# A change to a kernel

A Trainium2 kernel in raw Bass. Each change is traced through the code before it is run; then its result is given, and at the end why.

## The inputs

From the reference program:

~~~python
kernel_name = 'mk_flamingo_gated_d4_seqx_r8_059d29'
~~~

The reference program's inputs, by name, type and shape:

~~~text
x: float32 [16, 128, 128]
ctx_1024: float32 [16, 128, 128]
mask_BxS2_bk0: bool [16, 128]
mask_BxSxS2_ik1: int32 [16, 128, 128]
g_xattn: float32 [4]
g_ffn: float32 [4]
L0_xattn_wq: float32 [128, 128]
L0_xattn_wk: float32 [128, 128]
L0_xattn_wv: float32 [128, 128]
L0_xattn_wo: float32 [128, 128]
L0_ffn_router_w: float32 [8, 128]
L0_ffn_router_b: float32 [8]
L0_ffn_expert_w: float32 [8, 128, 128]
L0_ffn_expert_b: float32 [8, 128]
L1_xattn_Wq: float32 [1024, 128]
L1_xattn_Wk: float32 [1024, 128]
L1_xattn_Wv: float32 [1024, 128]
L1_xattn_Wu: float32 [128, 1024]
L1_xattn_bu: float32 [128]
L1_xattn_qn_w: float32 [64]
L1_xattn_qn_b: float32 [64]
L1_xattn_kn_w: float32 [64]
L1_xattn_kn_b: float32 [64]
L1_ffn_Wr: float32 [128, 8]
L1_ffn_br: float32 [8]
L1_ffn_W_up: float32 [4, 128, 341]
L1_ffn_b_up: float32 [4, 341]
L1_ffn_W_down: float32 [8, 341, 128]
L1_ffn_b_down: float32 [8, 128]
L2_xattn_Wq: float32 [128, 1024]
L2_xattn_Wkv: float32 [128, 2048]
L2_xattn_Wout: float32 [1024, 128]
L2_xattn_b_out: float32 [128]
L2_ffn_gate_w1: float32 [128, 128]
L2_ffn_gate_b1: float32 [128]
L2_ffn_gate_w2: float32 [8, 128]
L2_ffn_gate_b2: float32 [8]
L2_ffn_W1: float32 [512, 128]
L2_ffn_b1: float32 [512]
L2_ffn_W2: float32 [128, 512]
L2_ffn_b2: float32 [128]
L2_ffn_TW1: float32 [8, 512, 128]
L2_ffn_Tb1: float32 [8, 512]
L2_ffn_TW2: float32 [8, 128, 512]
L2_ffn_Tb2: float32 [8, 128]
L3_xattn_gamma: float32 [128]
L3_xattn_beta: float32 [128]
L3_ffn_Wq: float32 [128, 128]
L3_ffn_Wk: float32 [128, 128]
L3_ffn_Wv: float32 [128, 128]
L3_ffn_Wo: float32 [128, 128]
L3_ffn_bo: float32 [128]
L3_ffn_Wr: float32 [128, 8]
L3_ffn_We1: float32 [8, 128, 512]
L3_ffn_be1: float32 [8, 512]
L3_ffn_We2: float32 [8, 512, 128]
L3_ffn_be2: float32 [8, 128]
L3_ffn_ln1_g: float32 [128]
L3_ffn_ln1_b: float32 [128]
L3_ffn_ln2_g: float32 [128]
L3_ffn_ln2_b: float32 [128]
~~~

## The kernel

This version passes the check below. Parts that the changes do not touch are left out, as marked.

~~~python
from contextlib import ExitStack
import numpy as np
import concourse.bass as bass
from concourse import mybir
F32 = mybir.dt.float32
I32 = mybir.dt.int32
U32 = mybir.dt.uint32
U8 = mybir.dt.uint8
BF16 = mybir.dt.bfloat16
ALU = mybir.AluOpType
ACT = mybir.ActivationFunctionType
AX = mybir.AxisListType
B, S, D = 16, 128, 128
H = 16
# ... lines 15 to 19 left out
def await_count(engine, semaphore, count):
    engine.wait_ge(semaphore, count)
    if not isinstance(count, int):
        engine.nop(nofuse=True)
class Item:
    def __init__(self, turn, offset, unroll, total):
        self.turn, self.offset, self.unroll = turn, offset, unroll
        self.number = turn * unroll + offset
        self.alive = not isinstance(turn, int) or 0 <= self.number < total
# ... lines 29 to 39 left out
    def part(self, parts):
        return self.turn * (self.unroll // parts) + self.offset // parts, self.offset % parts
    def older_than(self, k):
        return not isinstance(self.turn, int) or self.number >= k
def sweep(engine, total, unroll, depth, body, rolled=True):
    head = min(-(-(depth + max(2, unroll)) // unroll) * unroll, total) if rolled else total
    def step(turn, phase):
        body(lambda lag: Item(turn, phase - lag, unroll, total))
    for n in range(head):
        step(n // unroll, n % unroll)
    if total > head:
        with engine.Fori(head // unroll, total // unroll) as turn:
            for phase in range(unroll):
                step(turn, phase)
    for n in range(total, total + depth):
        step(n // unroll, n % unroll)
# ... lines 56 to 141 left out
def stage_correlation(nc, k):
    with ExitStack() as ctx:
        sem = lambda what: nc.alloc_semaphore(f"cor_{what}")
        sb = lambda what, shape, dt=F32: ctx.enter_context(nc.sbuf_tensor(f"cor_{what}", shape, dt))
# ... lines 146 to 153 left out
        inverted, corr_kept = sem("inverted"), sem("corr_kept")
        maxed, indexed, gathered = sem("maxed"), sem("indexed"), sem("gathered")
        with nc.Block(no_gpsimd_drain=True) as block:
# ... lines 157 to 162 left out
            def _(pool):
                pool.wait_ge(k.loaded["ctx"], 16)
                def body(at):
# ... lines 166 to 173 left out
            def _(pe):
                pe.wait_ge(k.loaded["dft"], 16)
                pe.wait_ge(k.loaded["w0"], 16)
                def body(at):
# ... lines 178 to 199 left out
                    if b.alive:
# ... lines 201 to 207 left out
                        last.then_inc(inverted, 1)
                sweep(pe, B, 2, 2, body)
            @block.scalar
            def _(act):
                def body(at):
# ... lines 213 to 227 left out
                    if b.alive:
                        n, p = b.number, b.slot(2)
                        await_count(act, inverted, n + 1)
# ... lines 231 to 235 left out
            def _(dve):
                def body(at):
                    b = at(0)
                    if b.alive:
                        n, p = b.number, b.slot(2)
                        await_count(dve, keys_kept, n + 1)
                        if b.older_than(2):
                            await_count(dve, inverted, n - 1)
# ... lines 244 to 262 left out
        rows = sb("rows", [128, B * 8])
# ... lines 264 to 297 left out
        y_done, updated, summed = sem("y_done"), sem("updated"), sem("summed")
        v_bank, mix_bank, g_bank, y_bank = k.ps[0:2], k.ps[2:4], k.ps[4:6], k.ps[6:8]
        QUADS = B // 4
        with nc.Block(no_gpsimd_drain=True) as block:
            @block.tensor
            def _(pe):
# ... lines 304 to 319 left out
                for q in range(QUADS):
# ... lines 321 to 336 left out
                    last.then_inc(y_done, 1)
            @block.scalar
            def _(act):
                def keep_products(q):
# ... lines 341 to 346 left out
                    if q >= 2:
                        act.wait_ge(y_done, q - 1)
                    act.activation(g[:, p, :], g_bank[p][:, :], ACT.Copy).then_inc(g_kept, 1)
                keep_products(0)
                for q in range(QUADS):
                    p = q % 2
                    act.wait_ge(mix_turned, q + 1)
                    if q >= 2:
                        act.wait_ge(y_done, q - 1)
# ... lines 356 to 361 left out
            def _(dve):
                def mixing(q):
                    if q >= 2:
                        dve.wait_ge(mix_turned, q - 1)
                    dve.tensor_tensor(mix[:, q % 2, :].rearrange("p (b h c) -> p b h c", b=4, c=8),
                                      k.hmask.unsqueeze(1).unsqueeze(3).to_broadcast([128, 4, H, 8]),
                                      rows[:, q * 32:(q + 1) * 32].rearrange("p (b c) -> p b c", c=8)
                                      .unsqueeze(2).to_broadcast([128, 4, H, 8]), ALU.mult).then_inc(mixed, 1)
                mixing(0)
                mixing(1)
                for q in range(QUADS):
# ... lines 373 to 375 left out
                    dve.wait_ge(y_done, q + 1)
# ... lines 377 to 414 left out
def router_softmax(nc, k, name):
    with ExitStack() as ctx:
        top = ctx.enter_context(nc.sbuf_tensor(f"{name}_top", [128, B], F32))
        chain, shifted, exped = (nc.alloc_semaphore(f"{name}_{what}")
# ... lines 419 to 422 left out
        def _(dve):
# ... lines 424 to 429 left out
            dve.reciprocal(top[:, :], top[:, :]).then_inc(chain, 1)
# ... lines 431 to 436 left out
def gate_biases(nc, k, name):
    with ExitStack() as ctx:
        turned, kept, done = (nc.alloc_semaphore(f"{name}_gates_{what}") for what in ("turned", "kept", "done"))
# ... lines 440 to 491 left out
def add_experts_0(nc, k, moments):
    with ExitStack() as ctx:
# ... lines 494 to 499 left out
        means, meaned = ctx.enter_context(nc.sbuf_tensor("e0_means", [128, 2 * H], F32)), sem("meaned")
# ... lines 501 to 503 left out
        def _(pool):
            def body(at):
# ... lines 506 to 513 left out
        def _(pe):
            pe.wait_ge(k.loaded["w1"], 16)
            def body(at):
# ... lines 517 to 530 left out
        def _(dve):
            def body(at):
# ... lines 533 to 559 left out
def stage_head_attention(nc, k, name, wq, wk, wv, wo, bias_row, gate, qk_norm=None, key_mask=None):
    W = 64
    G = B * 4
# ... lines 563 to 569 left out
    with ExitStack() as ctx:
        sem = lambda what: nc.alloc_semaphore(f"{name}_{what}")
        sb = lambda what, shape, dt=F32: ctx.enter_context(nc.sbuf_tensor(f"{name}_{what}", shape, dt))
        xs, cs, cv = sb("xs", [128, 2, D]), sb("cs", [128, 2, D]), sb("cv", [128, 2, D])
        qT, kT = sb("qT", [128, 2, 8 * 128]), sb("kT", [128, 2, 8 * 128])
        va, oT = sb("va", [128, 2, H, W + 1]), sb("oT", [128, 2, 8 * 128])
        shifted, probs, pT = sb("shifted", [128, 2, 512]), sb("probs", [128, 2, 512]), sb("pT", [128, 2, 512])
        mx, rec, on = sb("mx", [128, 2, 4]), sb("rec", [128, 2, 4]), sb("on", [128, 2, 4, 2, W])
# ... lines 578 to 583 left out
        scored, maxed, subtracted, exped = sem("scored"), sem("maxed"), sem("subtracted"), sem("exped")
        p_turned, p_kept = sem("p_turned"), sem("p_kept")
        v_projected, v_kept, weighted = sem("v_projected"), sem("v_kept"), sem("weighted")
        inverted, o_normed, o_turned, o_kept = sem("inverted"), sem("o_normed"), sem("o_turned"), sem("o_kept")
        y_done = sem("y_done")
        norm = Norm(nc, ctx, name, k)
        score_bank, value_bank, qkt_bank, out_bank = [k.ps[0], k.ps[1]], k.ps[4], k.ps[6], k.ps[7]
        project_bank, turn_bank = ([k.ps[2], k.ps[3]], [k.ps[5]]) if qk_norm is not None else ([k.ps[5]], [k.ps[2], k.ps[3]])
# ... lines 592 to 594 left out
        def _(pool):
            pool.memset(va[:, :, :, W:W + 1], 1.0).then_inc(cleared, 1)
            def body(at):
# ... lines 598 to 608 left out
        def _(pe):
# ... lines 610 to 621 left out
            def values(i):
# ... lines 623 to 625 left out
                if i.older_than(1):
                    await_count(pe, o_normed, m)
# ... lines 628 to 631 left out
                last.then_inc(weighted, 1)
# ... lines 633 to 643 left out
            def turn_o(i, at):
                await_count(pe, o_normed, i.number + 2 - i.offset % 2)
# ... lines 646 to 651 left out
            def scores(i):
                m, (b, g), p = i.number, i.part(4), (i.offset // 4) % 2
                await_count(pe, qk_kept, 4 * b + (3 if g < 2 else 4))
                if i.older_than(2):
                    await_count(pe, subtracted, m)
# ... lines 657 to 662 left out
                for j in range(4):
                    at_pair = (2 * g + j) * 128
                    for a in range(2):
                        last = pe.matmul(score_bank[a][:, j * 128:(j + 1) * 128], qT[halves[a], p, at_pair:at_pair + 128],
                                         kT[halves[a], p, at_pair:at_pair + 128],
                                         start=key_mask is None, stop=key_mask is None or j == 3)
                        if j == 3:
                            last.then_inc(scored, 1)
            def output(i, at):
# ... lines 672 to 675 left out
                pe.matmul(y, k.ones[0:1, :], bias_row, start=True, stop=False)
                for j in range(8):
                    last = pe.matmul(y, oT[:, p, j * 128:(j + 1) * 128], wo[:, j * 128:(j + 1) * 128],
                                     start=False, stop=j == 7)
                last.then_inc(y_done, 1)
            def project_v(i, at):
                m, (b, g), p = i.number, i.part(4), (i.offset // 4) % 2
# ... lines 683 to 699 left out
            def project_qk(i):
                m, (b, g), p = i.number, i.part(4), (i.offset // 4) % 2
# ... lines 702 to 704 left out
                bank = project_bank[i.slot(projects)]
# ... lines 706 to 717 left out
            def body(at):
# ... lines 719 to 730 left out
                if at(lag["turn_x"]).ends_batch:
                    await_out_bank(at, ("turn_o", "out"))
                    norm.transpose(pe, batch_of(at(lag["turn_x"])), out_bank[:, 384:512])
# ... lines 734 to 737 left out
            sweep(pe, G, 8, depth, body, rolled=False)
        @block.scalar
        def _(act):
            act.preload_act_table_set(LOG_EXP)
            def square(i):
# ... lines 743 to 745 left out
                act.activation(sq[:, :], project_bank[i.slot(projects)][:, :], ACT.Square).then_inc(squared, 1)
            def keep_o(i):
                m, (b, g), p = i.number, i.part(4), (i.offset // 4) % 2
                await_count(act, o_turned, m + 1)
                if g == 0 and i.older_than(8):
                    await_count(act, y_done, b - 1)
                act.activation(oT[:, p, g * 256:(g + 1) * 256], out_bank[:, 0:256],
                               ACT.Copy).then_inc(o_kept, 1)
            def log_variance(i):
                v = ssq[:, i.slot(2), :]
                await_count(act, ssq_ready, i.number + 1)
                act.activation(v, v, ACT.Ln, bias=k.eps5[:, 0:1], scale=1.0 / W).then_inc(qk_logged, 1)
            def keep_qk(i):
                m, (b, g), p = i.number, i.part(4), (i.offset // 4) % 2
                await_count(act, qk_turned if qk_norm is not None else qk_projected, m + 1)
                bank = qkt_bank if qk_norm is not None else project_bank[i.slot(projects)]
                if g == 0 and i.older_than(8):
                    await_count(act, scored, 4 * b - 4)
                target = (qT if g < 2 else kT)[:, p, (g % 2) * 512:(g % 2) * 512 + 512]
# ... lines 765 to 775 left out
            def keep_p(i):
                m, p = i.number, i.slot(2)
                await_count(act, p_turned, m + 1)
                if i.older_than(2):
                    await_count(act, weighted, m - 1)
                act.activation(pT[:, p, :], turn_bank[i.slot(turns)][:, :], ACT.Copy).then_inc(p_kept, 1)
            def keep_v(i):
                m, (b, g), p = i.number, i.part(4), (i.offset // 4) % 2
                await_count(act, v_projected, m + 1)
                if g == 0 and i.older_than(8):
                    await_count(act, weighted, 4 * b - 4)
                if isinstance(m, int) and m < 4:
                    act.wait_ge(cleared, 1)
                act.activation(va[:, p, 4 * g:4 * g + 4, 0:W],
                               qkt_bank[:, 0:256].rearrange("p (h w) -> p h w", h=4),
                               ACT.Copy).then_inc(v_kept, 1)
            def exponentials(i):
                m, p = i.number, i.slot(2)
                await_count(act, subtracted, m + 1)
                if i.older_than(2):
                    await_count(act, p_turned, m - 1)
                act.activation(probs[:, p, :], shifted[:, p, :], ACT.Exp, scale=W ** -0.5).then_inc(exped, 1)
            def body(at):
                if at(lag["normalise"]).ends_batch:
                    norm.rstd(act, batch_of(at(lag["normalise"])))
# ... lines 801 to 816 left out
            sweep(act, G, 8, depth, body, rolled=False)
        @block.vector
        def _(dve):
            def head_sums(i):
# ... lines 821 to 823 left out
                dve.tensor_reduce(ssq[:, i.slot(2), :], sq[:, :].rearrange("p (h w) -> p h w", w=W), AX.X,
                                  ALU.add).then_inc(ssq_ready, 1)
            o = value_bank[:, 0:4 * (W + 1)].rearrange("p (h w) -> p h w", h=4)
            def invert_sums(i):
                m, p = i.number, i.slot(2)
                await_count(dve, weighted, m + 1)
                dve.reciprocal(rec[:, p, :], o[:, :, W:W + 1].rearrange("p h w -> p (h w)")).then_inc(inverted, 1)
            def normalise_o(i):
                m, p = i.number, i.slot(2)
                await_count(dve, inverted, m + 1)
                if i.older_than(4):
                    await_count(dve, o_turned, m - 2 - i.offset % 2)
                dve.tensor_tensor(on[:, i.offset // 2 % 2, :, i.offset % 2, :], o[:, :, 0:W],
                                  rec[:, p, :].unsqueeze(2).to_broadcast([128, 4, W]),
                                  ALU.mult).then_inc(o_normed, 1)
            def normalise_qk(i):
# ... lines 840 to 843 left out
                dve.tensor_tensor(qn[:, p, :].rearrange("p (h w) -> p h w", w=W),
                                  project_bank[i.slot(projects)][:, :].rearrange("p (h w) -> p h w", w=W),
                                  ssq[:, p, :].unsqueeze(2).to_broadcast([128, 8, W]),
                                  ALU.mult).then_inc(qk_normed, 1)
            def maxima(i):
                await_count(dve, scored, i.number + 1)
                dve.tensor_reduce(mx[:, i.slot(2), :], score_bank[i.slot(2)][:, :].rearrange("p (h s) -> p h s", h=4),
                                  AX.X, ALU.max).then_inc(maxed, 1)
            def subtract(i):
# ... lines 853 to 856 left out
                dve.tensor_tensor(shifted[:, p, :].rearrange("p (h s) -> p h s", h=4),
                                  score_bank[p][:, :].rearrange("p (h s) -> p h s", h=4),
                                  mx[:, p, :].unsqueeze(2).to_broadcast([128, 4, S]),
                                  ALU.subtract).then_inc(subtracted, 1)
            def body(at):
# ... lines 862 to 865 left out
                if at(lag["normalise"]).ends_batch:
                    norm.normalise(dve, batch_of(at(lag["normalise"])))
# ... lines 868 to 873 left out
                if at(lag["out"]).ends_batch:
                    b = batch_of(at(lag["out"]))
                    await_count(dve, y_done, b.number + 1)
                    norm.update(dve, b, out_bank[:, 256:384], k.tg[:, gate:gate + 1])
                if at(lag["turn_x"]).ends_batch:
                    norm.keep(dve, batch_of(at(lag["turn_x"])), out_bank[:, 384:512])
                if at(lag["values"]).alive:
                    normalise_o(at(lag["values"]))
            sweep(dve, G, 8, depth, body, rolled=False)
def batch_of(item):
    return Item(item.turn, item.offset // 4, item.unroll // 4, B)
def centre_projections(act, k, halves, means, meaned):
    W, HEADS = 64, 2 * H
    head = lambda tensor, h: tensor[:, h * W:(h + 1) * W]
    act.wait_ge(k.loaded["a1"], 16)
    for h in range(HEADS):
        act.activation(head(halves, h), head(k.a1, h), ACT.Identity, scale=-1.0 / W,
# ... lines 891 to 897 left out
def stage_attention_2(nc, k):
    with ExitStack() as ctx:
        mask_row = ctx.enter_context(nc.sbuf_tensor("mask_row", [128, B * S], BF16))
# ... lines 901 to 913 left out
def choose_tokens(nc, k, early):
    CAP = B * S // E
# ... lines 916 to 918 left out
    with ExitStack() as ctx:
        sem = lambda what: nc.alloc_semaphore(f"choice_{what}")
        sb = lambda what, shape, dt=F32: ctx.enter_context(nc.sbuf_tensor(f"choice_{what}", shape, dt))
        floor, cand = sb("floor", [128, E], I32), sb("cand", [128, TRIED + 1, E], I32)
        above = sb("above", [128, B, TRIED, E], BF16)
        ones_bf = sb("ones", [128, 128], BF16)
# ... lines 925 to 931 left out
        with nc.Block(no_gpsimd_drain=True) as block:
# ... lines 933 to 991 left out
            def _(pe):
# ... lines 993 to 1008 left out
                pe.matmul(k.ps[1][:, 0:128], k.ones, flat(over), start=True, stop=True)
                pe.matmul(k.ps[2][:, 0:128], k.ones, flat(same), start=True, stop=True)
# ... lines 1011 to 1018 left out
def expert_quads(nc, k, name, groups, blocks, per_group, up, up_bias, down, function, finish_of, wait_for,
                 early=None):
    READY = 0 if early is None else early.shape[1]
    width = per_group * D
# ... lines 1023 to 1025 left out
    ADDS = 4 * per_group
    with ExitStack() as ctx:
        sem = lambda what: nc.alloc_semaphore(f"{name}_{what}")
        hidden = ctx.enter_context(nc.sbuf_tensor(f"{name}_hidden", [128, 2, NB, 512], F32))
        up_done, hidden_ready, down_done, added = (sem("up_done"), sem("hidden_ready"), sem("down_done"),
                                                   sem("added"))
# ... lines 1032 to 1035 left out
        def is_ready(item):
            return isinstance(item.number, int) and item.number < READY
# ... lines 1038 to 1045 left out
        def _(pe):
            for w in wait_for:
                pe.wait_ge(k.loaded[w], 16)
            def body(at):
                i = at(0)
                if i.alive and not is_ready(i):
                    m, (q, g) = i.number, i.part(groups)
                    for f, rows in enumerate(blocks):
                        n = (m - READY) * NB + f
                        if not isinstance(n, int) or n >= UPS:
                            await_count(pe, hidden_ready, n - UPS + 1)
                        bank = up_bank_of(i, f)
                        pe.matmul(bank[0:rows, :], up(g, f), col(k.XNT, q, 512), start=True,
                                  stop=True).then_inc(up_done, 1)
                i = at(1)
                if i.alive:
                    m, (q, g), p = i.number, i.part(groups), i.slot(2)
# ... lines 1063 to 1065 left out
                    for j in range(4):
                        if i.older_than(1):
                            await_count(pe, added, m * ADDS - ADDS + (j + 1) * per_group)
                        for f, rows in enumerate(blocks):
                            last = pe.matmul(down_bank[j][:, 0:width], layer[0:rows, f, j * 128:(j + 1) * 128],
# ... lines 1071 to 1073 left out
            sweep(pe, 4 * groups, groups, finish.depth * pace + FINISH, body)
        @block.scalar
        def _(act):
            def body(at):
                i = at(0)
                if i.alive and not is_ready(i):
                    m, (q, g), p = i.number, i.part(groups), i.slot(2)
                    for f, rows in enumerate(blocks):
# ... lines 1082 to 1084 left out
                        act.activation(hidden[0:rows, p, f, :], up_bank_of(i, f)[0:rows, :], function,
                                       bias=up_bias(g, f)).then_inc(hidden_ready, 1)
                finish.scalar(act, batch_at(at))
            sweep(act, 4 * groups, groups, finish.depth * pace + FINISH, body)
        @block.vector
        def _(dve):
            def body(at):
                i = at(1)
                if i.alive:
                    m, (q, g) = i.number, i.part(groups)
                    for j in range(4):
                        await_count(dve, down_done, m * 4 + j + 1)
                        total = col(k.XN, 4 * q + j)
                        for e in range(per_group):
                            n = m * ADDS + j * per_group + e
                            if e:
                                await_count(dve, added, n)
                            elif i.older_than(1):
                                await_count(dve, added, n - ADDS + per_group)
                            dve.scalar_tensor_tensor(
                                out=total, in0=down_bank[j][:, e * D:(e + 1) * D],
                                scalar=gate_column(k, 4 * q + j, g * per_group + e), in1=total,
                                op0=ALU.mult, op1=ALU.add).then_inc(added, 1)
                finish.vector(dve, batch_at(at), turn_bank, added, ADDS * groups)
            sweep(dve, 4 * groups, groups, finish.depth * pace + FINISH, body)
class UpdateFinish:
# ... lines 1111 to 1120 left out
    def vector(self, dve, batch, bank, added, per_quad):
# ... lines 1122 to 1124 left out
        n, (q, _) = b.number, b.part(4)
        x = col(self.k.X, n)
        await_count(dve, added, q * per_quad + per_quad)
# ... lines 1128 to 1156 left out
def norm_pass(nc, k, name, moments):
    with ExitStack() as ctx:
        logged, rstd, normed, turned = (nc.alloc_semaphore(f"{name}_pass_{what}") for what in (
            "logged", "rstd", "normed", "turned"))
        block = ctx.enter_context(nc.Block(no_gpsimd_drain=True))
        bank = k.ps[0:4]
# ... lines 1163 to 1184 left out
def stage_modulated_mlp(nc, k):
    F, NM, J = 512, E + 1, 8
    R = NM * J
    CHUNKS, PER_CHUNK = 8, 4
    BANKS = CHUNKS * PER_CHUNK
    with ExitStack() as ctx:
        sem = lambda what: nc.alloc_semaphore(f"mod_{what}")
        sb = lambda what, shape, dt=F32: ctx.enter_context(nc.sbuf_tensor(f"mod_{what}", shape, dt))
# ... lines 1193 to 1203 left out
        def load_chunk(sp, n):
            rows = k.mod_weights[n * 4 * R:(n + 1) * 4 * R, :]
            sp.dma_start(slots[n % 5][0:R, :].rearrange("p (r f) -> p r f", r=4),
                         rows.rearrange("(r p) f -> p r f", p=R)).then_inc(loaded[n], 16)
        with nc.Block(no_gpsimd_drain=True) as block:
# ... lines 1209 to 1234 left out
            def _(act):
# ... lines 1236 to 1241 left out
                act.activation(gates[:, :], k.ps[4][0:NM, 0:B], ACT.Identity, scale=1.0 / S,
                               bias=k.modw[0:NM, 210:211]).then_inc(g_kept, 1)
                act.activation(gate_rows[:, :], k.ps[4][0:R, B:2 * B], ACT.Identity, scale=1.0 / S,
# ... lines 1245 to 1271 left out
        u_done, u_ready, y_done = sem("u_done"), sem("u_ready"), sem("y_done")
# ... lines 1273 to 1281 left out
        with nc.Block(no_gpsimd_drain=True) as block:
# ... lines 1283 to 1288 left out
            def _(pe):
# ... lines 1290 to 1324 left out
                for n in range(B):
# ... lines 1326 to 1334 left out
                    pe.matmul(y, k.ones[0:NM, :], col(row_bias, n), start=True, stop=False)
# ... lines 1336 to 1338 left out
                    last.then_inc(y_done, 1)
            @block.scalar
            def _(act):
# ... lines 1342 to 1344 left out
                def keep_w2(n):
                    act.wait_ge(turned2, n + 1)
                    if n >= 2:
                        act.wait_ge(y_done, n - 1)
                    act.activation(w2[:, n % 2, :], k.ps[6 + n % 2][:, :], ACT.Copy).then_inc(w2_ready, 1)
                def gelu(n):
                    act.wait_ge(u_done, n + 1)
                    if n >= 2:
                        act.wait_ge(y_done, n - 1)
# ... lines 1354 to 1366 left out
            def _(dve):
# ... lines 1368 to 1377 left out
                for n in range(B):
# ... lines 1379 to 1381 left out
                    dve.wait_ge(y_done, n + 1)
# ... lines 1383 to 1389 left out
def stage_masked_attention(nc, k):
    NEG = -9e15
    with ExitStack() as ctx:
        sem = lambda what: nc.alloc_semaphore(f"single_{what}")
        sb = lambda what, shape, dt=F32: ctx.enter_context(nc.sbuf_tensor(f"single_{what}", shape, dt))
        hidden_key, open_key, fill = sb("hidden_key", [128, 512]), sb("open_key", [128, 2, 512]), sb("fill", [128, 2, 512])
        logits, probs, pT = sb("logits", [128, 2, 512]), sb("probs", [128, 2, 512]), sb("pT", [128, 2, 512])
        mx, rec = sb("mx", [128, 2, 4]), sb("rec", [128, 2, 4])
# ... lines 1398 to 1401 left out
        scored, chain, shifted, exped = sem("scored"), sem("chain"), sem("shifted"), sem("exped")
        turned, kept, weighted, varied, logged, rstd = (sem(w) for w in ("turned", "kept", "weighted", "varied",
                                                                         "logged", "rstd"))
        with nc.Block(no_gpsimd_drain=True) as block:
# ... lines 1406 to 1430 left out
            def _(pe):
                for q in range(4):
# ... lines 1433 to 1436 left out
                    last.then_inc(scored, 1)
                for q in range(4):
# ... lines 1439 to 1452 left out
                    last.then_inc(weighted, 1)
            @block.scalar
            def _(act):
                act.preload_act_table_set(LOG_EXP)
                for q in range(4):
# ... lines 1458 to 1462 left out
                    if q >= 2:
                        act.wait_ge(weighted, q - 1)
# ... lines 1465 to 1471 left out
            def _(dve):
# ... lines 1473 to 1481 left out
                def softmax_rows(q):
                    p, l = q % 2, logits[:, q % 2, :]
                    dve.wait_ge(scored, q + 1)
# ... lines 1485 to 1492 left out
                def output(q):
                    p = q % 2
                    dve.wait_ge(exped, q + 1)
                    link(dve.tensor_reduce(rec[:, p, :], four(probs[:, p, :]), AX.X, ALU.add))
                    link(dve.reciprocal(rec[:, p, :], rec[:, p, :]))
                    dve.wait_ge(weighted, q + 1)
                    link(dve.tensor_tensor(four(o[:, p, :]), four(k.ps[6 + p][:, :]), wide(rec[:, p, :]), ALU.mult))
# ... lines 1500 to 1522 left out
                dve.tensor_scalar(k.affine3(1), k.affine3(1), k.tg[:, 3:4], None, ALU.mult).then_inc(scaled, 1)
                softmax_rows(0)
                softmax_rows(1)
                for q in range(4):
                    output(q)
                    if q + 2 < 4:
                        softmax_rows(q + 2)
                    if q:
                        add(q - 1)
                add(3)
# ... lines 1533 to 1546 stand in the diff
        mx, rec = sb("mx", [128, 2, 4]), sb("rec", [128, S])
        oT = sb("oT", [128, S])
        r1, stats, out = sb("r1", [128, D]), sb("stats", [128, 8]), sb("out", [128, 2, D])
        staged, cleared, own_ready = sem("staged"), sem("cleared"), sem("own_ready")
        projected, qkv_kept, k_spread = sem("projected"), sem("qkv_kept"), sem("k_spread")
        scored, maxed, subtracted, exped = sem("scored"), sem("maxed"), sem("subtracted"), sem("exped")
        p_turned, p_kept, weighted, inverted = sem("p_turned"), sem("p_kept"), sem("weighted"), sem("inverted")
        o_normed, y_done = sem("o_normed"), sem("y_done")
        added, summed, spread, logged, rstd = (sem(w) for w in ("added", "summed", "spread", "logged", "rstd"))
# ... lines 1556 to 1562 stand in the diff
            pool.memset(va[:, :, :], 0.0).then_inc(cleared, 1)
            pool.memset(ones[:, :], 0.0).then_inc(cleared, 1)
            pool.wait_ge(cleared, 2)
            pool.memset(ones[:, :].rearrange("p (j w) -> p j w", w=40)[:, :, 0:W], 1.0).then_inc(cleared, 1)
            def body(at):
                i = at(PROJECT)
                if i.alive and i.offset % 4 == 0:
                    b = batch_of(i)
                    if b.older_than(2):
                        await_count(pool, projected, b.number - 1)
                    pool.tensor_copy(xs[:, b.slot(2), :], col(k.XNT, b.number)).then_inc(staged, 1)
                i = at(BLOCKS)
                if i.alive and i.offset % 4 == 0:
                    b = batch_of(i)
                    n, p = b.number, b.slot(2)
                    await_count(pool, qkv_kept, n + 1)
                    if b.older_than(2):
                        await_count(pool, scored, 4 * n - 4)
                    elif n == 0:
                        pool.wait_ge(own_ready, 1)
                    pool.tensor_tensor(kD[:, p, :, :], kT[:, p, :].unsqueeze(1).to_broadcast([128, 4, S]),
                                       own[:, :].unsqueeze(2).to_broadcast([128, 4, S]), ALU.mult).then_inc(k_spread, 1)
                i = at(AFFINE)
                if i.alive and i.offset % 4 == 3:
                    b = batch_of(i)
                    n, p = b.number, b.slot(2)
                    await_count(pool, scaled_ready, n + 1)
                    if b.older_than(2):
                        await_count(pool, out_turned, n - 1)
                        await_count(pool, copied, n - 1)
                    pool.tensor_tensor(out[:, p, :], scaled[:, p, :], k.affine3(2), ALU.mult).then_inc(chain, 1)
                    await_count(pool, chain, n + 1)
# ... lines 1595 to 1601 stand in the diff
                pe.wait_ge(k.loaded[w], 16)
            def body(at):
                i = at(PROJECT)
                if i.alive and i.offset % 4 == 0:
                    b = batch_of(i)
                    n, p = b.number, b.slot(2)
# ... lines 1608 to 1630 stand in the diff
                    n, p = b.number, b.slot(2)
# ... lines 1632 to 1640 stand in the diff
                                last = pe.matmul(value_bank[32 * c:32 * c + 32, at_column:at_column + S],
                                                 stationary[:, first:first + 32], pT[:, p, c, j * 128:(j + 1) * 128],
                                                 start=j == 0, stop=j == 3, tile_position=(0, 32 * c))
                                if at_column and j == 3:
                                    last.then_inc(weighted, 1)
                i = at(TURN_P)
                if i.alive:
                    m, p = i.number, i.slot(2)
                    await_count(pe, exped, m + 1)
                    if i.older_than(2):
                        await_count(pe, p_kept, m - 1)
                    for j in range(4):
# ... lines 1653 to 1665 stand in the diff
                i = at(TURN_OUT)
# ... lines 1667 to 1675 stand in the diff
            def body(at):
                i = at(EXP)
                if i.alive:
                    m, p = i.number, i.slot(2)
                    await_count(act, subtracted, m + 1)
                    if i.older_than(2):
                        await_count(act, p_turned, m - 1)
                    act.activation(probs[:, p, :], shifted[:, p, :], ACT.Exp, scale=W ** -0.5).then_inc(exped, 1)
                i = at(KEEP_QKV)
                if i.alive and i.offset % 4 == 0:
                    b = batch_of(i)
                    n, p = b.number, b.slot(2)
                    await_count(act, projected, n + 1)
# ... lines 1689 to 1700 stand in the diff
                    b, v = batch_of(i), stats[:, 7:8]
                    await_count(act, spread, b.number + 1)
# ... lines 1703 to 1709 stand in the diff
                    await_count(act, p_turned, m + 1)
# ... lines 1711 to 1721 stand in the diff
                    bank = score_bank[i.offset % 4][:, :].rearrange("p (h s) -> p h s", h=4)
                    await_count(dve, scored, m + 4 - i.offset % 4)
                    dve.tensor_reduce(mx[:, p, :], bank, AX.X, ALU.max).then_inc(maxed, 1)
                i = at(NORMALISE)
                if i.alive and i.offset % 4 == 3:
                    b = batch_of(i)
                    n, p = b.number, b.slot(2)
                    await_count(dve, rstd, n + 1)
                    if b.older_than(2):
# ... lines 1731 to 1746 stand in the diff
                    await_count(dve, maxed, m + 1)
                    if i.older_than(2):
                        await_count(dve, exped, m - 1)
                    dve.tensor_tensor(shifted[:, p, :].rearrange("p (h s) -> p h s", h=4), score_bank[i.offset % 4][:, :].rearrange("p (h s) -> p h s", h=4),
                                      mx[:, p, :].unsqueeze(2).to_broadcast([128, 4, S]),
                                      ALU.subtract).then_inc(subtracted, 1)
                i = at(KEEP)
                if i.alive and i.offset % 4 == 3:
                    n = batch_of(i).number
                    await_count(dve, out_turned, n + 1)
                    dve.tensor_scalar(col(k.XNT, n), turned_out, 1.0, None, ALU.mult).then_inc(out_kept, 1)
                i = at(ADD)
                if i.alive and i.offset % 4 == 3:
                    n = batch_of(i).number
                    await_count(dve, y_done, n + 1)
                    dve.tensor_tensor(r1[:, :], y_bank, col(k.XN, n), ALU.add).then_inc(added, 1)
                    await_count(dve, added, n + 1)
# ... lines 1764 to 1770 stand in the diff
        best, first = sb("best", [128, 2, B]), sb("first", [128, B])
        hot, rest = sb("hot", [128, 2, B, E]), sb("rest", [128, B, E])
        weight = sb("weight", [128, 2, B])
        chain, shifted, exped = (nc.alloc_semaphore(f"two_{w}") for w in ("chain", "shifted", "exped"))
        block = ctx.enter_context(nc.Block(no_gpsimd_drain=True))
        wide = [128, B, E]
        @block.vector
        def _(dve):
            links = [0]
            def link(instruction):
# ... lines 1781 to 1798 left out
            link(dve.reciprocal(first[:, :], first[:, :]))
# ... lines 1800 to 1807 left out
class SumFinish:
# ... lines 1809 to 1818 left out
    def vector(self, dve, batch, bank, added, per_quad):
# ... lines 1820 to 1822 left out
        n, (q, _) = b.number, b.part(4)
        total = col(self.k.XN, n)
        await_count(dve, added, q * per_quad + per_quad)
# ... lines 1826 to 1835 left out
def stage_experts_3(nc, k):
# ... lines 1837 to 1841 left out
    with ExitStack() as ctx:
# ... lines 1843 to 1850 left out
        chain, logged, rstd, shifts, normed, scaled, base = (nc.alloc_semaphore(f"final_{w}") for w in (
# ... lines 1852 to 1897 left out
def flamingo_layers(nc, dram, out):
    k = Shared()
    with ExitStack() as ctx:
        def sb(name, shape, dt=F32):
            return ctx.enter_context(nc.sbuf_tensor(name, shape, dt))
        def sem(name):
            return nc.alloc_semaphore(name)
        k.ps = [ctx.enter_context(nc.psum_tensor(f"bank{i}", [128, BANK], F32)) for i in range(8)]
# ... lines 1906 to 1910 left out
        k.ones, k.before, k.jmask = consts[:, 153:281], consts[:, 281:409], consts[:, 409:417]
# ... lines 1912 to 1921 left out
        k.gateT, k.bias_blocks = sb("gateT", [128, S]), sb("bias_blocks", [128, B * D])
# ... lines 1923 to 1930 left out
        k.mask_ik1 = sb("mask_ik1", [128, B * S], I32)
        k.out1, k.out = k.ctx, out
        k.dram = dram
        k.mask_bk0 = sb("mask_bk0", [65, B * S], U8)
# ... lines 1935 to 1958 left out
def layouts(v):
    tok = lambda a: np.ascontiguousarray(np.transpose(a, (1, 0, 2)).reshape(S, B * D))
    feat = lambda a: np.ascontiguousarray(np.transpose(a, (2, 0, 1)).reshape(D, B * S))
# ... lines 1962 to 1964 left out
    t = np.arange(S)
    angle = 2 * np.pi * ((t[:, None] * t[None, :]) % S) / S
# ... lines 1967 to 1975 left out
    gate_b = np.concatenate([v["L2_ffn_gate_b2"], np.ones(1, f)])
# ... lines 1977 to 1980 left out
    out = {
        "x": tok(v["x"]), "ctx": cat(tok(v["ctx_1024"]), feat(v["ctx_1024"])),
        "gates": cat(bc(v["g_xattn"]), bc(v["g_ffn"])),
        "consts": cat(np.eye(128, dtype=f), (p[:, None] // 8 == np.arange(16)).astype(f),
                      np.broadcast_to(np.arange(8, dtype=f), (128, 8)), (128.0 + p % 8)[:, None].astype(f),
                      np.ones((128, 128), f), (p[:, None] < p[None, :]).astype(f),
                      (p[:, None] % 8 == np.arange(8)).astype(f)),
        "dft": cat((cos + sin).astype(f), (cos - sin).astype(f), cos.astype(f), (-sin).astype(f),
                   ((cos + sin) / S).astype(f)),
# ... lines 1990 to 1994 left out
        "mask_bk0": np.ascontiguousarray(v["mask_BxS2_bk0"]).reshape(1, B * S),
# ... lines 1996 to 2021 left out
def kernel(**inputs):
# ... lines 2023 to 2028 left out
    out = nc.dram_tensor("out_x", (S, B * D), F32, kind="ExternalOutput").ap()
    flamingo_layers(nc, drams, out)
    r = _run(nc, [{f"in_{name}": a for name, a in arrays.items()}], core_ids=[0])
    return np.transpose(r.results[0]["out_x"].reshape(S, B, D), (1, 0, 2))
~~~

## The check

Each version is built for the chip and then run in the instruction-level simulator with its race detector on. The run must end, and the outputs must be finite and agree with the reference within bounds. A version can fail by a data race, a semaphore race, a deadlock, NaN or inf, wrong values, a read of memory that it has not written, or a refusal by the build. The simulator fills memory that was never written with NaN and refuses most reads of bytes that still belong to an earlier tile.

## Change 1, to the kernel above

~~~diff
--- before.py
+++ after.py
@@ -1533,14 +1533,13 @@
         norm_pass(nc, k, "single", moments)
 def stage_block_attention(nc, k):
     G, W = B * 4, 8
-    PROJECT, KEEP_QKV, BLOCKS, SCORE, EXP, TURN_P, VALUES, NORM_O, OUT, ADD, NORMALISE, KEEP, TURN_OUT = \
-        0, 1, 2, 3, 5, 5, 6, 6, 7, 7, 8, 10, 10
-    AFFINE = 9
+    PROJECT, KEEP_QKV, BLOCKS, SCORE, EXP, TURN_P, KEEP_P, VALUES, NORM_O, OUT, ADD, NORMALISE, AFFINE, KEEP, TURN_OUT = \
+        0, 1, 2, 3, 5, 5, 6, 6, 8, 8, 9, 10, 11, 15, 15
     with ExitStack() as ctx:
         sem = lambda what: nc.alloc_semaphore(f"blk_{what}")
         sb = lambda what, shape, dt=F32: ctx.enter_context(nc.sbuf_tensor(f"blk_{what}", shape, dt))
         xs, qT, kT = sb("xs", [128, 2, D]), sb("qT", [128, 2, S]), sb("kT", [128, 2, S])
-        kD, va = sb("kD", [128, 2, 4, S]), sb("va", [128, 2, H * 40])
+        kD, va = sb("kD", [128, 2, 4, S]), sb("va", [128, 3, H * 40])
         own, ones = sb("own", [128, 4]), sb("ones", [128, 4 * 40])
         scaled = sb("scaled", [128, 2, D])
         shifted, probs, pT = sb("shifted", [128, 2, 512]), sb("probs", [128, 2, 512]), sb("pT", [128, 2, 4, 512])
@@ -1556,7 +1555,7 @@
         chain, scaled_ready, copied = sem("chain"), sem("scaled_ready"), sem("copied")
         out_ready, out_turned, out_kept = sem("out_ready"), sem("out_turned"), sem("out_kept")
         score_bank, turn_bank, value_bank, project_bank = k.ps[0:4], k.ps[4:6], k.ps[6], k.ps[7]
-        turned_out = y_bank = project_bank[:, 384:512]
+        turned_out, y_bank = project_bank[:, 384:512], value_bank[:, 256:384]
         block = ctx.enter_context(nc.Block(no_gpsimd_drain=True))
         @block.gpsimd
         def _(pool):
@@ -1595,7 +1594,7 @@
                     pool.tensor_tensor(out[:, p, :], out[:, p, :], k.affine3(3), ALU.add).then_inc(out_ready, 1)
                     await_count(pool, out_ready, n + 1)
                     pool.tensor_copy(col(k.out1, n), out[:, p, :]).then_inc(copied, 1)
-            sweep(pool, G, 8, TURN_OUT, body)
+            sweep(pool, G, 8, TURN_OUT, body, rolled=False)
         @block.tensor
         def _(pe):
             for w in ("w3", "bias3", "small3"):
@@ -1608,23 +1607,12 @@
                     await_count(pe, staged, n + 1)
                     if b.older_than(1):
                         await_count(pe, qkv_kept, n)
-                    if b.older_than(3):
-                        await_count(pe, added, n - 2)
+                    if b.older_than(5):
+                        await_count(pe, out_kept, n - 4)
                     pe.matmul(project_bank[:, 0:128], k.w3[:, 0:128], xs[:, p, :], start=True, stop=True)
                     pe.matmul(project_bank[:, 128:256], k.w3[:, 128:256], xs[:, p, :], start=True, stop=True)
                     pe.matmul(project_bank[:, 256:384], xs[:, p, :], k.w3[:, 256:384], start=True,
                               stop=True).then_inc(projected, 1)
-                i = at(SCORE)
-                if i.alive and i.offset % 4 == 0:
-                    m, (b, g), p = i.number, i.part(4), (i.offset // 4) % 2
-                    await_count(pe, k_spread, b + 1)
-                    if i.older_than(4):
-                        await_count(pe, subtracted, m)
-                    for r in range(4):
-                        rows = slice(32 * r, 32 * r + 32)
-                        pe.matmul(score_bank[r][:, :], qT[rows, p, :],
-                                  kD[rows, p, :, :].rearrange("p h s -> p (h s)"), start=True,
-                                  stop=True).then_inc(scored, 1)
                 i = at(VALUES)
                 if i.alive and i.offset % 4 == 3:
                     b = batch_of(i)
@@ -1632,9 +1620,10 @@
                     await_count(pe, p_kept, 4 * n + 4)
                     if b.older_than(1):
                         await_count(pe, o_normed, n)
+                        await_count(pe, added, n)
                     else:
                         pe.wait_ge(cleared, 3)
-                    for at_column, stationary, per_group in ((0, va[:, p, :], 160), (S, ones[:, :], 0)):
+                    for at_column, stationary, per_group in ((0, va[:, n % 3, :], 160), (S, ones[:, :], 0)):
                         for j in range(4):
                             for c in range(4):
                                 first = c * per_group + 32 * j
@@ -1653,13 +1642,21 @@
                         last = pe.matmul(turn_bank[p][:, j * 128:(j + 1) * 128],
                                          probs[:, p, j * 128:(j + 1) * 128], k.ident, start=True, stop=True)
                     last.then_inc(p_turned, 1)
+                i = at(SCORE)
+                if i.alive and i.offset % 4 == 0:
+                    m, (b, g), p = i.number, i.part(4), (i.offset // 4) % 2
+                    await_count(pe, k_spread, b + 1)
+                    if i.older_than(4):
+                        await_count(pe, subtracted, m)
+                    for r in range(4):
+                        rows = slice(32 * r, 32 * r + 32)
+                        pe.matmul(score_bank[r][:, :], qT[rows, p, :],
+                                  kD[rows, p, :, :].rearrange("p h s -> p (h s)"), start=True,
+                                  stop=True).then_inc(scored, 1)
                 i = at(OUT)
                 if i.alive and i.offset % 4 == 3:
                     b = batch_of(i)
                     await_count(pe, o_normed, b.number + 1)
-                    if b.older_than(1):
-                        await_count(pe, out_kept, b.number)
-                    await_count(pe, qkv_kept, min(b.number + 3, B) if isinstance(b.number, int) else b.number + 3)
                     pe.matmul(y_bank, k.ones[0:1, :], k.bias3[0:1, :], start=True, stop=False)
                     pe.matmul(y_bank, oT[:, :], k.w3[:, 384:512], start=False,
                               stop=True).then_inc(y_done, 1)
@@ -1667,9 +1664,9 @@
                 if i.alive and i.offset % 4 == 3:
                     b = batch_of(i)
                     await_count(pe, out_ready, b.number + 1)
-                    await_count(pe, qkv_kept, min(b.number + 4, B) if isinstance(b.number, int) else b.number + 4)
+                    await_count(pe, qkv_kept, min(b.number + 5, B))
                     pe.transpose(turned_out, out[:, b.slot(2), :], k.ident).then_inc(out_turned, 1)
-            sweep(pe, G, 8, TURN_OUT, body)
+            sweep(pe, G, 8, TURN_OUT, body, rolled=False)
         @block.scalar
         def _(act):
             act.preload_act_table_set(LOG_EXP)
@@ -1689,12 +1686,13 @@
                     if b.older_than(2):
                         await_count(act, scored, 4 * n - 4)
                         await_count(act, k_spread, n - 1)
-                        await_count(act, weighted, 4 * n - 4)
+                        if b.older_than(3):
+                            await_count(act, weighted, 4 * n - 8)
                     elif n == 0:
                         act.wait_ge(cleared, 1)
                     act.activation(qT[:, p, :], project_bank[:, 0:128], ACT.Copy)
                     act.activation(kT[:, p, :], project_bank[:, 128:256], ACT.Copy)
-                    act.activation(va[:, p, :].rearrange("p (h w) -> p h w", w=40)[:, :, 0:W], project_bank[:, 256:384].rearrange("p (h w) -> p h w", w=W),
+                    act.activation(va[:, n % 3, :].rearrange("p (h w) -> p h w", w=40)[:, :, 0:W], project_bank[:, 256:384].rearrange("p (h w) -> p h w", w=W),
                                    ACT.Copy).then_inc(qkv_kept, 1)
                 i = at(NORMALISE)
                 if i.alive and i.offset % 4 == 3:
@@ -1703,7 +1701,7 @@
                     act.activation(v, v, ACT.Ln, bias=k.eps5[:, 1:2]).then_inc(logged, 1)
                     await_count(act, logged, b.number + 1)
                     act.activation(v, v, ACT.Exp, scale=-0.5).then_inc(rstd, 1)
-                i = at(TURN_P)
+                i = at(KEEP_P)
                 if i.alive:
                     m, p = i.number, i.slot(2)
                     (b, g), q = i.part(4), (i.offset // 4) % 2
@@ -1711,11 +1709,21 @@
                     if i.older_than(8):
                         await_count(act, weighted, 4 * b - 4)
                     act.activation(pT[:, q, g, :], turn_bank[p][:, :], ACT.Copy).then_inc(p_kept, 1)
-            sweep(act, G, 8, TURN_OUT, body)
+            sweep(act, G, 8, TURN_OUT, body, rolled=False)
         @block.vector
         def _(dve):
             dve.tensor_reduce(own[:, :], k.hmask.rearrange("p (r j) -> p j r", j=4), AX.X, ALU.add).then_inc(own_ready, 1)
             def body(at):
+                i = at(NORM_O)
+                if i.alive and i.offset % 4 == 3:
+                    b = batch_of(i)
+                    n = b.number
+                    await_count(dve, weighted, 4 * n + 4)
+                    dve.reciprocal(rec[:, :], value_bank[:, S:2 * S]).then_inc(inverted, 1)
+                    await_count(dve, inverted, n + 1)
+                    if b.older_than(1):
+                        await_count(dve, y_done, n)
+                    dve.tensor_tensor(oT[:, :], value_bank[:, 0:S], rec[:, :], ALU.mult).then_inc(o_normed, 1)
                 i = at(SCORE)
                 if i.alive:
                     m, p = i.number, i.slot(2)
@@ -1731,16 +1739,6 @@
                         await_count(dve, out_ready, n - 1)
                     dve.tensor_scalar(scaled[:, p, :], r1[:, :], stats[:, 6:7], stats[:, 7:8], ALU.subtract,
                                       ALU.mult).then_inc(scaled_ready, 1)
-                i = at(NORM_O)
-                if i.alive and i.offset % 4 == 3:
-                    b = batch_of(i)
-                    n = b.number
-                    await_count(dve, weighted, 4 * n + 4)
-                    dve.reciprocal(rec[:, :], value_bank[:, S:2 * S]).then_inc(inverted, 1)
-                    await_count(dve, inverted, n + 1)
-                    if b.older_than(1):
-                        await_count(dve, y_done, n)
-                    dve.tensor_tensor(oT[:, :], value_bank[:, 0:S], rec[:, :], ALU.mult).then_inc(o_normed, 1)
                 i = at(SCORE)
                 if i.alive:
                     m, p = i.number, i.slot(2)
@@ -1764,7 +1762,7 @@
                     dve.bn_stats(stats[:, 0:6], r1[:, :]).then_inc(summed, 1)
                     await_count(dve, summed, n + 1)
                     dve.bn_aggr(stats[:, 6:8], stats[:, 0:6]).then_inc(spread, 1)
-            sweep(dve, G, 8, TURN_OUT, body)
+            sweep(dve, G, 8, TURN_OUT, body, rolled=False)
 def choose_two(nc, k):
     with ExitStack() as ctx:
         sb = lambda what, shape: ctx.enter_context(nc.sbuf_tensor(f"two_{what}", shape, F32))
~~~

### Trace

1. Diff in order.
 - Lags: KEEP_P is new at 6. VALUES stays 6, NORM_O/OUT become 8, ADD 9, NORMALISE 10, AFFINE 11, and KEEP/TURN_OUT 15.
 - `va` goes from 2 to 3 slots (+2560 bytes per partition).
 - `y_bank` moves to `value_bank[:, 256:384]`. `turned_out` stays in `project_bank[:, 384:512]`.
 - All five sweeps become `rolled=False`.
 - PE PROJECT waits `out_kept` n-4 instead of `added`. SCORE moves after TURN_P. VALUES also waits `added`.
 - OUT loses its `out_kept` and `qkv_kept` waits. TURN_OUT waits `qkv_kept` min(b+5, B).
 - ACT: the `weighted` wait for `va` is loosened, and the pT copy runs at KEEP_P.
 - DVE: NORM_O moves to the front of the body.

2. Names and indices. There are fifteen names and fifteen values. With `rolled=False`, `head = total` = 64, so every number is an int and `n % 3` and `min(b.number + 5, B)` are well defined. Steps run 0..78. A per-batch block with offset 3 and lag L runs at step 4b+3+L, so TURN_OUT 15 is at step 78, the last step. Growth is small and the total cannot be formed from the printed lines.

3. `va` in three slots. Batch n overwrites the slot of n-3. Is that slot read out? `weighted` rises by 4 per batch, so batch n-3 ends at 4n-8, which is exactly `await_count(act, weighted, 4 * n - 8)`. The increments sit on the later ones-group, and the Trainium skill's TensorE page says matmuls complete in program order. For n=2, slot 2 holds only the memset, and ACT already waited `cleared` at n=0. The reader uses `va[:, n % 3, :]` with the same n. This closes.

4. `y_bank` in the value bank. OUT b waits `o_normed` b+1, so DVE has finished reading columns 0:256. VALUES b+1 (step 4b+13) follows OUT b (step 4b+11) on PE and waits `o_normed` b+1 and `added` b+1, so DVE's read of y is over before PE writes the bank again. The `start=True` of OUT clears has_written bits over the bank, but both groups of VALUES b are closed by then. The operands are legal, PE writing PSUM and DVE reading one PSUM tensor. This closes with `await_count(pe, added, n)`.

5. Could the reordering deadlock? Taking batch b:
 - VALUES b (PE 4b+9) needs `p_kept` 4b+4 from ACT step 4b+9, which needs TURN_P at PE step 4b+8.
 - NORM_O b (DVE 4b+11, first in the body) needs only VALUES b. OUT b (PE 4b+11) follows it.
 - SCORE b+2 (PE 4b+11) needs `subtracted` 4b+8 from DVE step 4b+10. The maxima at DVE 4b+11 come after NORM_O, so no cycle forms.
 - ADD b (DVE 4b+12) needs OUT b. ACT NORMALISE is at 4b+13, DVE NORMALISE at 4b+13, AFFINE at 4b+14, and TURN_OUT at 4b+18.
 - KEEP_QKV b+2 (ACT 4b+9) needs `weighted` 4b, which is VALUES b-1 at PE 4b+5.
 - PROJECT n (PE 4n) needs KEEP n-5 at DVE 4n-2, which needs TURN_OUT n-5 at PE 4n-2.
 Every wait points at earlier work. No cycle is found.

6. Project bank, middle trip. TURN_OUT 0 is at step 18, after PROJECT 4 (step 16), and waits `qkv_kept` 5, so ACT has read batches 0..4. PROJECT 5 at step 20 waits `out_kept` 1, which is KEEP 0. So DVE's read of `turned_out` ends before PE writes the bank and before ACT reads batch 5. TURN_OUT 1 (step 22) comes after PROJECT 5. The same holds through PROJECT 15 (step 60, `out_kept` 11).

7. The tail, where no PROJECT is left. What holds TURN_OUT b+1 until KEEP b has read `turned_out`? The old OUT line `await_count(pe, out_kept, b.number)` did so, and it is removed.
 - TURN_OUT 12 (PE 66) against KEEP 11 (DVE 62): VALUES 14 (PE 65) waits `added` 14, from ADD 13 at DVE step 64, behind KEEP 11 on DVE's strict FIFO. Covered.
 - TURN_OUT 13 (PE 70) against KEEP 12 (DVE 66): VALUES 15 (PE 69) waits `added` 15, from DVE step 68. Covered.
 - TURN_OUT 14 (PE 74) against KEEP 13 (DVE 70): OUT 15 (PE 71) waits `o_normed` 16, from DVE step 71. Covered.
 - TURN_OUT 15 (PE 78) against KEEP 14 (DVE 74): PE has no block between steps 75 and 77, so only TURN_OUT 15's own waits remain.

8. Those two waits in detail. `qkv_kept` min(20, 16) = 16 was met long before. `out_ready` 16 comes from pool AFFINE 15, which waits `scaled_ready` 16, `out_turned` 14, `copied` 14 and its own `chain`. `out_turned` 14 is TURN_OUT 13. `scaled_ready` 16 is DVE NORMALISE 15 at step 63+10 = 73, one step before KEEP 14 at 59+15 = 74. Behind it, `rstd` 16 needs `spread` 16 from ADD 15 at DVE step 72, also earlier. No path passes through `out_kept` 15.
 Thus after TURN_OUT 14 raises `out_turned` to 15, DVE's `dve.tensor_scalar(col(k.XNT, n), turned_out, ...)` and PE's `pe.transpose(turned_out, out[:, 1, :], ...)` for batch 15 are unordered. They share the same bytes, and the skill's PSUM page treats a TensorE write beside a VectorE read of one bank and quadrant as a collision.

9. Remaining places. `oT` is guarded by `y_done` n. `pT` is guarded by `weighted` 4b-4. The turn banks are guarded by `p_kept` m-1 and the score banks by `subtracted`. `out` slot 1 for batch 15 is guarded by `out_turned` 14. `stats` and `r1` are reused at ADD b+1, after NORMALISE b, and are guarded by its wait for `y_done` b+2, since OUT b+1 waits `o_normed` b+2, from DVE step 4b+15, behind NORMALISE b at 4b+13. All close.

10. Weighing. One fault remains: the last transpose may overwrite or collide with `turned_out` while KEEP 14 reads it. Nothing orders the pair, although pool's work on batch 15 may separate them in time. A race detector that follows semaphore order should report it before any value differs. The forecast is a data race on the project bank at the final batch.

Verdict before the run: it fails with a data race (chance of passing: 24 in 100).

### Result

The version failed with a data race.

~~~text
PsumBankConflict: PSUM bank conflict (core 0): PE WRITE(bank7) and the earlier DVE READ(bank7) both use PSUM bank 7, partitions 0-31, and nothing orders them: the earlier instruction is DVE instruction #1959 and engine PE is only synchronized with DVE instructions through #1958.
Prior Instruction I-17082 : DVE TensorScalarPtr wait:S[blk_out_turned]>=15 out=[dt.float32@XNT_set+1792:[[2048, 128], [1, 128]]] in=[dt.float32@bank7_set+384:[[512, 128], [1, 128]], 1] op0=AluOpType.mult reverse0=False op1=AluOpType.bypass reverse1=False apply_transpose=False is_tensor_scalar_addr=False is_scalar_tensor_tensor=False is_tensor_tensor_scan=False negate_second_output=False  update:S[blk_out_kept]++1
Current Instruction I-15963 :  PE Matmult wait:S[blk_qkv_kept]>=16 out=[dt.float32@bank7_set+384:[[512, 128], [1, 128]]] in=[dt.float32@consts_set:[[417, 128], [1, 128]], dt.float32@blk_out_set+128:[[256, 128], [1, 128]]] start_tensor_calc=True stop_tensor_calc=True is_transpose=True tile_size=(128, 128) tile_position=(0, 0)  update:S[blk_out_turned]++1
~~~

## Trying a fix

Steps 7 and 8 found this fault. PE's current transpose, whose printed wait is `blk_qkv_kept` >= 16, is TURN_OUT 15; DVE #1959, waiting `blk_out_turned` >= 15, is KEEP 14. PE is synchronized only through #1958. TURN_OUT 15 must wait for `out_kept` 15.

~~~diff
--- before.py
+++ after.py
@@ -1666,4 +1666,6 @@
                     await_count(pe, out_ready, b.number + 1)
                     await_count(pe, qkv_kept, min(b.number + 5, B))
+                    if b.older_than(1):
+                        await_count(pe, out_kept, b.number)
                     pe.transpose(turned_out, out[:, b.slot(2), :], k.ident).then_inc(out_turned, 1)
             sweep(pe, G, 8, TURN_OUT, body, rolled=False)
~~~

TURN_OUT b now waits until KEEP b-1 has read `turned_out`, which covers batch 15 without relying on PROJECT or VALUES. KEEP b-1 stands at DVE step 4b+14 and TURN_OUT b at PE step 4b+18, so the wait points at earlier work and should form no cycle. No memory is added. The reported pair lies at the end of the block, so the small remaining risk is a fault in a later stage or in the outputs. Chance of passing: 92 in 100.

The patched version passed the check.

The pass confirms that the new wait ordered the last transpose behind KEEP 14's read; no other fault showed, and the patched version was not run on a chip. It cures the fault and keeps all of change 1's lines. It gives up no printed overlap: for batches 1 to 14 the waits of PROJECT, VALUES or OUT already held the transpose until the previous KEEP had read. No other printed place needs mending.

## Why change 1 failed

The deciding rule comes from the message: accesses by two engines to one PSUM bank and the same partitions must be ordered. Before the change, OUT's `await_count(pe, out_kept, b.number)` stood ahead of TURN_OUT on PE and protected `turned_out`.

The Trainium skill's PSUM page says that such an overlap on a chip raises `PSUM_COLLISION` and spoils reads. Whether these two would overlap in time was not run; Pool's AFFINE 15 work likely delays the transpose.

The trace in hindsight. The forecast of a data race was right. Step 8 decided it: `scaled_ready` 16 comes from DVE step 73, one step before KEEP 14, and "No path passes through `out_kept` 15". Step 7's cover for TURN_OUT 12 to 14 recounts correctly (VALUES 14, VALUES 15 and OUT 15), and the conflict appears first at batch 15.

Two steps hold a false sentence. Step 1 says "All five sweeps become `rolled=False`"; the diff changes four: pool, tensor, scalar and vector. Nothing later rests on that count. Step 5 says that NORM_O b "needs only VALUES b"; from batch 1 on it also waits `await_count(dve, y_done, n)`, which is OUT b-1 at PE step 4b+7. That is earlier work, so the finding of no cycle stands.

To carry over. When a change removes a wait that guarded a region reused each batch, find for every batch what still holds the next write until the previous read is over. Walk the final batches too, where the waits of later batches that covered it in passing no longer run, and check that the last write still waits for the read before it.
